# A change to a kernel

A Trainium2 kernel in Tile. Each change is traced through the code before it is run; then its result is given, and at the end why.

## The kernel

This version passes the check below. Parts that the changes do not touch are left out, as marked.

~~~python
import heapq
from contextlib import ExitStack
import concourse.bass as bass
import concourse.tile as tile
from concourse import bass_isa, mybir
from concourse._compat import with_exitstack
from concourse.masks import make_identity
F32 = mybir.dt.float32
BF16 = mybir.dt.bfloat16
U32 = mybir.dt.uint32
AF = mybir.ActivationFunctionType
ALU = mybir.AluOpType
AX = mybir.AxisListType
P = 128
C = 256
NK = C // P
TOK = 4096
NT = TOK // P
CH = 4
NCHUNK = NT // CH
CW = CH * P
G = 32
GC = C // G
ROW = 64
CODES = 1024
CK = 32
HEADS = 4
DH = 32
URGENT = 3000
LAG1, LEN1 = 0.06, 0.7
LAGR = 0.03
# ... lines 32 to 37 stand in the diff
    tc: tile.TileContext,
    x, xT, emb, emb_rows, wf, bf, wg, bg, wh, bh,
    w1, b1, w2, b2, w3, b3,
    w_qkv, w_out, b_out, gamma, beta,
    out,
):
    nc = tc.nc
    nb = x.shape[0]
    ctx.enter_context(nc.allow_non_contiguous_dma(reason="small weight vectors"))
# ... lines 47 to 53 stand in the diff
    wts = ctx.enter_context(tc.tile_pool(name="wts", bufs=1))
    small = ctx.enter_context(tc.tile_pool(name="small", bufs=2))
    dram = ctx.enter_context(tc.tile_pool(name="dram", bufs=2, space=bass.MemoryType.DRAM))
    ps_m = ctx.enter_context(tc.tile_pool(name="ps_m", bufs=4, space=bass.MemoryType.PSUM))
    ps_w = ctx.enter_context(tc.tile_pool(name="ps_w", bufs=2, space=bass.MemoryType.PSUM))
    def bank(name):
        return ps_m.tile([P, 512], F32, tag="pm", name=name)
    def wide(name):
        return ps_w.tile([P, 1024], F32, tag="pw", name=name)
    ident = const.tile([P, P], F32, name="ident")
    make_identity(nc, ident)
    def blocks(name, size, value):
        t = const.tile([P, P], F32, name=name)
# ... lines 67 to 70 left out
            out=v, in_=v, compare_op=ALU.is_ge, fill=0.0, base=0,
            pattern=[[-size, n], [0, size]], channel_multiplier=1,
        )
        nc.gpsimd.affine_select(
            out=v, in_=v, compare_op=ALU.is_ge, fill=0.0, base=size - 1,
            pattern=[[size, n], [0, size]], channel_multiplier=-1,
# ... lines 77 to 84 stand in the diff
    neg_mat = s1p.tile([P, P], F32, tag="t4", name="neg_mat", bufs=5)
    nc.vector.memset(neg_mat, -1.0)
    neg32 = const.tile([P, 32], F32, name="neg32")
    nc.vector.memset(neg32, -1.0)
    half = const.tile([P, 1], F32, name="half")
# ... lines 90 to 95 stand in the diff
    ones3 = const.tile([P, P], BF16, name="ones3")
    nc.gpsimd.memset(ones3, 0.0)
    nc.gpsimd.memset(ones3[0:PARTS, :], 1.0)
    below = const.tile([P, PARTS - 1], F32, name="below")
    nc.gpsimd.memset(below, 1.0)
    nc.gpsimd.affine_select(
# ... lines 102 to 104 left out
    def row_tile(name):
        t = const.tile([P, 2, C], BF16, name=name)
        nc.gpsimd.memset(t, 0.0)
        return t
    h_row, qv_row, x_row = row_tile("h_row"), row_tile("qv_row"), row_tile("x_row")
    def put_row(dst, v, weight, tag, plus=None):
        v3 = small.tile([P, NK, PARTS], F32, tag="v3", name=f"v3_{tag}")
        nc.scalar.copy(v3, v.unsqueeze(2).to_broadcast([P, NK, PARTS]))
        pb = bank(f"prow_{tag}")
        weight(pb[:PARTS, :C], v3, plus)
        row = small.tile([PARTS, C], F32, tag="prow", name=f"row_{tag}", bufs=1)
        nc.scalar.copy(row, pb[:PARTS, :C])
        for n in range(PARTS - 1):
            top = small.tile([PARTS, C], BF16, tag="ptop", name=f"top_{tag}_{n}", bufs=1)
            nc.gpsimd.tensor_copy(top, row)
            off = small.tile([PARTS, C], F32, tag="poff", name=f"off_{tag}_{n}", bufs=1)
            nc.gpsimd.tensor_tensor(off, top, below[0:PARTS, n : n + 1].to_broadcast([PARTS, C]), ALU.mult)
            nc.gpsimd.tensor_tensor(row, row, off, ALU.subtract)
        nc.gpsimd.tensor_copy(dst[0:PARTS, :, :], row.unsqueeze(1).to_broadcast([PARTS, 2, C]))
    def by_weight(w):
        def make(out, v3, plus):
            for k in range(NK):
                nc.tensor.matmul(
                    out, lhsT=v3[:, k, :], rhs=w[:, k, :], start=(k == 0), stop=(plus is None and k == NK - 1),
                    skip_group_check=True,
                )
            for k in range(NK if plus is not None else 0):
                nc.tensor.matmul(
                    out[:, k * P : (k + 1) * P], lhsT=plus[:, k, :], rhs=ident, start=False, stop=(k == NK - 1),
# ... lines 134 to 136 left out
    def by_identity(out, v3, plus):
        for k in range(NK):
            nc.tensor.matmul(out[:, k * P : (k + 1) * P], lhsT=v3[:, k, :], rhs=ident, start=True, stop=True)
    e_raw = s2p.tile([P, NK, CODES], F32, tag="x0b", name="e_raw", bufs=2)
    nc.sync.dma_start(out=e_raw, in_=emb.rearrange("(k p) n -> p k n", p=P))
    e2 = const.tile([P, NK, CODES], F32, name="e2")
    nc.scalar.mul(e2, e_raw, 2.0)
    e_sq = s2p.tile([P, NK, CODES], F32, tag="x2b", name="e_sq", bufs=2)
    nc.vector.tensor_tensor(e_sq, e_raw, e_raw, ALU.mult)
    ne2 = const.tile([P, CODES], F32, name="ne2")
    for hf in range(2):
        pe = bank(f"pe_{hf}")
# ... lines 149 to 158 left out
    gam = s3p.tile([P, C], F32, tag="v2", name="gam", bufs=4)
    nc.scalar.dma_start(out=gam, in_=gamma.rearrange("(o n) -> o n", o=1).to_broadcast([P, C]))
    def centred(src, name):
        t = const.tile([P, 2, C], F32, name=name)
        nc.scalar.dma_start(out=t[:, 0, :], in_=src)
        m = small.tile([P, 1], F32, tag="cen", name=f"cen_{name}")
        nc.vector.tensor_reduce(m, t[:, 0, :], AX.X, ALU.add)
        nc.vector.tensor_scalar(m, m, -1.0 / C, None, ALU.mult)
        nc.vector.tensor_scalar(t[:, 0, :], t[:, 0, :], m, None, ALU.add)
        nc.vector.tensor_tensor(t[:, 1, :], t[:, 0, :], gam, ALU.mult)
        return t
    wo2 = centred(w_out, "wo2")
    bo2 = centred(b_out.rearrange("(o n) -> o n", o=1).to_broadcast([P, C]), "bo2")
    nc.vector.tensor_scalar(bo2, bo2, float(DH ** 0.5 / HEADS), None, ALU.mult)
    bfg = const.tile([P, 1], F32, name="bfg")
    for n, v in enumerate((bf, bf, bg, bg)):
        nc.scalar.dma_start(out=bfg[n * CK : (n + 1) * CK, :], in_=v.rearrange("(n o) -> n o", o=1))
    bh3 = const.tile([P, NK, PARTS], F32, name="bh3")
    for n in range(PARTS):
        nc.scalar.dma_start(out=bh3[:, :, n], in_=bh.rearrange("(k p) -> p k", p=P))
    one = const.tile([P, 1], F32, name="one")
    nc.vector.memset(one, 1.0)
    bet = const.tile([P, NK], F32, name="bet")
    nc.scalar.dma_start(out=bet, in_=beta.rearrange("(k p) -> p k", p=P))
    wrow_raw = const.tile([P, NK, 4], F32, name="wrow_raw")
    for n, w in enumerate((w1, w2, w3)):
        nc.scalar.dma_start(out=wrow_raw[:, :, n : n + 1], in_=w.rearrange("(k p o) -> p k o", p=P, o=1))
    wrow_n = const.tile([P, NK, P], F32, name="wrow_n")
    nc.vector.memset(wrow_n, 0.0)
    brow = const.tile([P, 1], F32, name="brow")
    nc.vector.memset(brow, 0.0)
    for n, bias in enumerate((b1, b2, b3)):
        for j in range(4):
            col = 32 * j + n
            nc.scalar.dma_start(out=brow[col : col + 1, :], in_=bias.rearrange("(n o) -> n o", o=1))
    attn = []
    for n in range(2):
        t = const.tile([P, CH, P], F32, name=f"attn_{n}")
        nc.vector.memset(t, 0.0)
        attn.append(t)
    m8s = []
    for n in range(4):
        t = const.tile([P, 8], F32, name=f"m8_{n}")
        nc.vector.memset(t, 3.0e38)
        m8s.append(t)
    def stats_tile(kind, name):
        return small.tile([P, NK, NCHUNK, 6], F32, tag=f"gn_st{kind}", name=name, bufs=1)
    def chunk_stats(st, xt, ch):
        for k in range(NK):
            nc.vector.bn_stats(st[:, k, ch, :], xt[:, k, :])
    def gn_finish(st, kind, b):
        tag = f"{kind}_{b}"
        mv = small.tile([P, NK, 2], F32, tag="gn_mv", name=f"mv_{tag}")
        for k in range(NK):
            nc.vector.bn_aggr(mv[:, k, :], st[:, k, :, :].rearrange("p c s -> p (c s)"))
# ... lines 214 to 220 stand in the diff
        nc.tensor.matmul(pv[:, 0:NK], lhsT=gmat, rhs=mv[:, :, 1], start=True, stop=False)
        nc.tensor.matmul(pv[:, 0:NK], lhsT=gmat, rhs=d2, start=False, stop=True)
# ... lines 223 to 229 stand in the diff
        return scale, nmean, nbias
    def scaled(t, scale, engine):
        for k in range(NK):
            v = t[:, k]
            if engine is nc.scalar:
                nc.scalar.activation(v, v, AF.Copy, scale=scale[:, k : k + 1])
            else:
                engine.tensor_scalar(v, v, scale[:, k : k + 1], None, ALU.mult)
    norm0 = {}
    def stats0(b):
# ... lines 240 to 242 left out
        for ch in range(NCHUNK):
            xt = xb.tile([P, NK, CW], F32, tag="xb", name=f"xs_{tag}_{ch}")
            nc.sync.dma_start(out=xt, in_=src[:, :, ch * CW : (ch + 1) * CW])
            chunk_stats(st, xt, ch)
            yield 1.5
        with tc.high_priority(offset=URGENT):
            norm0[b] = gn_finish(st, "n0", b)
        yield 2
    x1_d, norm1 = {}, {}
    def stage1(b):
        tag = f"s1_{b}"
        scale, _, nbias = norm0.pop(b)
        src = xT[b].rearrange("(k p) n -> p k n", p=P)
        tok = x[b].rearrange("(t p) c -> p t c", p=P)
        xt, xc, xn, nx2, pxt = {}, {}, {}, {}, {}
        def load(ch):
            xt[ch] = xa.tile([P, NK, CW], F32, tag="xa", name=f"xt_{tag}_{ch}")
            nc.sync.dma_start(out=xt[ch], in_=src[:, :, ch * CW : (ch + 1) * CW])
        def tokens(ch):
            xc[ch] = s1p.tile([P, CH, C], F32, tag="xc", name=f"xc_{tag}_{ch}")
            nc.sync.dma_start(out=xc[ch], in_=tok[:, ch * CH : (ch + 1) * CH, :])
        def norm(ch):
            xn[ch] = s1p.tile([P, NK, CW], F32, tag="xn", name=f"xn_{tag}_{ch}")
            sq = s1p.tile([P, NK, CW], F32, tag="t4", name=f"sq_{tag}_{ch}", bufs=5)
            for k in range(NK):
                nc.scalar.activation(
                    xn[ch][:, k, :], xt[ch][:, k, :], AF.Identity, bias=nbias[:, k : k + 1], scale=scale[:, k : k + 1]
                )
                nc.scalar.activation(
                    sq[:, k, :], xt[ch][:, k, :], AF.Square, bias=nbias[:, k : k + 1], scale=scale[:, k : k + 1]
                )
            px = bank(f"px_{tag}_{ch}")
            for t in range(CH):
                for k in range(NK):
                    nc.tensor.matmul(
                        px[32 * t : 32 * t + 32, :P], lhsT=neg32, rhs=sq[:, k, t * P : (t + 1) * P],
                        start=(k == 0), stop=(k == NK - 1),
                    )
            xrow = small.tile([P, P], F32, tag="xrow", name=f"xrow_{tag}_{ch}", bufs=1)
            nc.scalar.copy(xrow, px[:, :P])
            pxt[ch] = bank(f"pxt_{tag}_{ch}")
            nc.tensor.transpose(pxt[ch][:, :P], xrow, ident)
        def norm_rows(ch):
            px = pxt.pop(ch)
            nx2[ch] = small.tile([P, CH], F32, tag="x2", name=f"nx2_{tag}_{ch}")
            nc.vector.tensor_copy(nx2[ch], px[:, :P].rearrange("p (t n) -> p t n", n=32)[:, :, 0])
        st1 = stats_tile(1, f"st1_{tag}")
        x1_d[b] = []
        def back(ch):
            for k in range(NK):
                pt = bank(f"pt_{tag}_{ch}_{k}")
                for t in range(CH):
                    nc.tensor.transpose(
                        pt[:, t * P : (t + 1) * P], xc[ch][:, t, k * P : (k + 1) * P], ident
                    )
# ... lines 298 to 304 stand in the diff
        norm(0)
        norm_rows(0)
        tokens(0)
        yield 4
        for ch in range(NCHUNK):
            for t in range(CH):
                T = ch * CH + t
                nn = s1p.tile([P, CODES], F32, tag="t4", name=f"nn_{tag}_{T}", bufs=5)
                nc.scalar.activation(nn, ne2, AF.Identity, bias=nx2[ch][:, t : t + 1])
                pd = wide(f"pd_{tag}_{T}")
                for hf in range(2):
                    cols = slice(hf * 512, (hf + 1) * 512)
                    for k in range(NK):
                        nc.tensor.matmul(
                            pd[:, cols], lhsT=xn[ch][:, k, t * P : (t + 1) * P], rhs=e2[:, k, cols],
                            start=(k == 0), stop=(k == NK - 1),
                        )
                nd = s1p.tile([P, CODES], F32, tag="t4", name=f"nd_{tag}_{T}", bufs=5)
                m8 = m8s[T % 4]
                nc.vector.tensor_tensor_reduce(
                    out=nd, in0=pd, in1=nn, scale=1.0, scalar=-3.0e38, op0=ALU.add, op1=ALU.max,
                    accum_out=m8[:, 0:1],
                )
                i8 = small.tile([P, 8], U32, tag="i8", name=f"i8_{tag}_{T}", bufs=4)
                nc.vector.max_index(i8, m8, nd)
                nc.gpsimd.indirect_dma_start(
                    out=xc[ch][:, t, :], out_offset=None,
                    in_=emb_rows, in_offset=bass.IndirectOffsetOnAxis(ap=i8[:, 0:1], axis=0),
                    compute_op=ALU.add,
                )
                yield 4
                if t == 1:
                    if ch + 1 < NCHUNK:
                        norm(ch + 1)
                        yield 2
                if t == 2:
                    if ch + 1 < NCHUNK:
                        norm_rows(ch + 1)
# ... lines 343 to 348 stand in the diff
                        load(ch + 2)
        back(NCHUNK - 1)
        with tc.high_priority(offset=URGENT):
            norm1[b] = gn_finish(st1, "n1", b)
        yield 3
    x2_d, norm2 = {}, {}
    def layer1(b):
        tag = f"l1_{b}"
        scale, nmean, _ = norm1.pop(b)
        x1 = x1_d.pop(b)
        wfg_n = wts.tile([P, NK, 2 * CK], F32, tag="wfg_n", name=f"wfg_{tag}")
        load_wfg(wfg_n)
        wh_n = wts.tile([P, NK, C], F32, tag="wh_n", name=f"wh_{tag}")
        nc.sync.dma_start(out=wh_n, in_=wh.rearrange("(k p) n -> p k n", p=P))
        xt = {}
        def load(ch):
            xt[ch] = xm.tile([P, NK, CW], F32, tag="xm", name=f"xt_{tag}_{ch}")
            nc.sync.dma_start(out=xt[ch], in_=x1[ch])
        load(0)
        load(1)
        with tc.high_priority(offset=URGENT):
            scaled(wfg_n, scale, nc.scalar)
            scaled(wh_n, scale, nc.vector)
            pb = bank(f"pb_{tag}")
            for n in range(4):
                for k in range(NK):
                    nc.tensor.matmul(
                        pb[n * CK : (n + 1) * CK, 0:1], lhsT=wfg_n[:, k, (n // 2) * CK : (n // 2 + 1) * CK],
                        rhs=nmean[:, k : k + 1], start=(k == 0), stop=(k == NK - 1),
                    )
            bfg_n = small.tile([P, 1], F32, tag="bfg_n", name=f"bfg_{tag}")
            nc.scalar.activation(bfg_n, pb[:, 0:1], AF.Identity, bias=bfg)
            put_row(h_row, nmean, by_weight(wh_n), f"h_{tag}", plus=bh3)
        yield 5
        hs = {}
        st2 = stats_tile(2, f"st2_{tag}")
        def attend(ch):
            X = xt[ch]
            pfg = bank(f"pfg_{tag}_{ch}")
            HW = CW // 2
            for k in range(NK):
                for n in range(4):
                    nc.tensor.matmul(
                        pfg[n * CK : (n + 1) * CK, :HW], lhsT=wfg_n[:, k, (n // 2) * CK : (n // 2 + 1) * CK],
                        rhs=X[:, k, (n % 2) * HW : (n % 2 + 1) * HW], start=(k == 0), stop=(k == NK - 1),
                    )
            fg = s1p.tile([2 * CK, 2, HW], F32, tag="t4", name=f"fg_{tag}_{ch}", bufs=5)
            for n in range(2):
                part = slice(2 * n * CK, 2 * (n + 1) * CK)
                nc.scalar.activation(fg[:, n, :], pfg[part, :HW], AF.Identity, bias=bfg_n[part, :])
            ph = wide(f"ph_{tag}_{ch}").rearrange("p (t c) -> p t c", c=C)
            for t in range(CH):
                for k in range(NK):
                    nc.tensor.matmul(
                        ph[:, t, :], lhsT=X[:, k, t * P : (t + 1) * P], rhs=wh_n[:, k, :],
                        start=(t % 2 == 0 and k == 0), stop=False, skip_group_check=True,
                    )
                if t % 2 == 1:
                    nc.tensor.matmul(
                        ph[:, t - 1 : t + 1, :], lhsT=ones3, rhs=h_row, start=False, stop=True, skip_group_check=True
# ... lines 409 to 414 stand in the diff
                part = slice(n * CK, (n + 1) * CK)
                for t in range(2):
                    cols = slice(t * P, (t + 1) * P)
                    nc.tensor.matmul(psc[:, t, :], lhsT=fg[part, 1, cols], rhs=fg[part, 0, cols], start=True, stop=True)
                for r in range(2):
                    rows = slice(r * ROW, (r + 1) * ROW)
                    nc.scalar.activation(at[rows, 2 * n : 2 * n + 2, rows], psc[rows, 0:2, rows], AF.Tanh, scale=0.5)
            for r in range(2):
                rows = slice(r * ROW, (r + 1) * ROW)
                nc.scalar.activation(at[rows, :, rows], at[rows, :, rows], AF.Identity, scale=0.5, bias=half[rows, :])
        x2_d[b] = []
        def mix(ch):
            at = attn[ch % 2]
            po = wide(f"po_{tag}_{ch}").rearrange("p (k n) -> p k n", k=NK)
            for t in range(CH):
                for k in range(NK):
                    nc.tensor.matmul(
                        po[:, k, t * P : (t + 1) * P], lhsT=hs[ch][:, t, k * P : (k + 1) * P], rhs=at[:, t, :],
                        start=True, stop=True,
# ... lines 434 to 452 stand in the diff
    gates_d, rows_d = {}, {}
    def rows2(b):
        tag = f"r2_{b}"
        scale, nmean, _ = norm2[b]
        with tc.high_priority(offset=URGENT):
            pb = bank(f"pbr_{tag}")
            for k in range(NK):
                nc.scalar.activation(
                    wrow_n[:, k, :].rearrange("p (j n) -> p j n", n=32)[:, :, 0:3],
                    wrow_raw[:, k : k + 1, 0:3].to_broadcast([P, 4, 3]), AF.Copy, scale=scale[:, k : k + 1],
                )
            for k in range(NK):
                nc.tensor.matmul(
                    pb[:, 0:1], lhsT=wrow_n[:, k, :], rhs=nmean[:, k : k + 1], start=(k == 0), stop=(k == NK - 1)
# ... lines 467 to 473 stand in the diff
            for j in range(4):
                xt = xb.tile([P, NK, CW], F32, tag="xb", name=f"xr_{tag}_{h}_{j}")
                nc.sync.dma_start(out=xt, in_=x2_d[b][4 * h + j])
                part = slice(32 * j, 32 * j + 32)
                for k in range(NK):
                    nc.tensor.matmul(
                        pr[part, :], lhsT=wrow_n[:, k, part], rhs=xt[:, k, :], start=(k == 0), stop=(k == NK - 1)
                    )
# ... lines 482 to 489 stand in the diff
            nc.vector.tensor_copy(
                x01[:, 16 * h : 16 * h + 16, :].rearrange("p (j t) n -> p j t n", t=CH),
# ... lines 492 to 502 stand in the diff
        ab = small.tile([P, 2], F32, tag="ab", name=f"ab_{tag}", bufs=1)
        nc.gpsimd.partition_all_reduce(ab, ext, P, bass_isa.ReduceOp.max)
        nmax = small.tile([P, NT], F32, tag="nmax", name=f"nmax_{tag}", bufs=1)
        nc.vector.tensor_scalar(nmax, x01[:, :, 1], ab[:, 0:1], -1.0, ALU.mult, ALU.mult)
# ... lines 507 to 550 stand in the diff
        scale, nmean, _ = norm2.pop(b)
        gd, x2 = gates_d.pop(b), x2_d.pop(b)
        st3 = stats_tile(3, f"st3_{tag}")
        xm_ = small.tile([P, NK], F32, tag="xm", name=f"xm_{tag}")
# ... lines 555 to 561 stand in the diff
                out=gb,
                in_=gd[ch * CH : (ch + 1) * CH, :].rearrange("t p -> (t p)").rearrange("(o n) -> o n", o=1)
                .to_broadcast([P, CW]),
            )
            for k in range(NK):
                u = s3p.tile([P, CW], F32, tag="u2", name=f"u_{tag}_{ch}_{k}")
                nc.scalar.activation(u, gb, AF.Identity, bias=one, scale=scale[:, k : k + 1])
                nc.vector.scalar_tensor_tensor(
# ... lines 570 to 579 stand in the diff
        yield 2
    def stage3(b):
        tag = f"s3_{b}"
        dst = out[b].rearrange("(t p) c -> p t c", p=P)
        x3 = x3_d.pop(b)
        scale, nmean, xm_ = norm3.pop(b)
        wk_n = wts.tile([P, NK, P], F32, tag="wk_n", name=f"wk_{tag}")
        nc.sync.dma_start(out=wk_n, in_=w_src[:, :, 1, :])
# ... lines 588 to 594 stand in the diff
            put_row(qv_row, nmean, by_weight(wqv_n), f"qv_{tag}")
        yield 4
        nkm = small.tile([P, NCHUNK], F32, tag="nkm", name=f"nkm_{tag}")
        ks = small.tile([P, NCHUNK], F32, tag="ks", name=f"ks_{tag}")
        al = small.tile([P, NCHUNK], F32, tag="al", name=f"al_{tag}")
        ksum = small.tile([P, 1], F32, tag="ksum", name=f"ksum_{tag}")
        ctxa = wts.tile([P, P], F32, tag="ctxa", name=f"ctx_{tag}")
        qvs, qTs = {}, []
        def queries(ch):
            qv = qvs.pop(ch)
            pq = bank(f"pq_{tag}_{ch}")
            for t in range(CH):
                nc.tensor.transpose(pq[:, t * P : (t + 1) * P], qv[:, t, 0, :], ident)
# ... lines 608 to 614 stand in the diff
            nc.sync.dma_start(out=xt, in_=x3[ch])
            pk = bank(f"pk_{tag}_{ch}")
            for k in range(NK):
                nc.tensor.matmul(pk, lhsT=wk_n[:, k, :], rhs=xt[:, k, :], start=(k == 0), stop=(k == NK - 1))
            now = nkm[:, ch : ch + 1]
# ... lines 620 to 626 stand in the diff
            if ch > 0:
                nc.gpsimd.tensor_tensor(ksum, ksum, al[:, ch : ch + 1], ALU.mult)
                nc.gpsimd.tensor_tensor(ksum, ksum, ks[:, ch : ch + 1], ALU.add)
            else:
                nc.gpsimd.tensor_copy(ksum, ks[:, 0:1])
            qv = s3p.tile([P, CH, 2, P], F32, tag="u4", name=f"qv_{tag}_{ch}")
            qvs[ch] = qv
            for pr in range(CH // 2):
                pqv = bank(f"pqv_{tag}_{ch}_{pr}").rearrange("p (j n) -> p j n", j=2)
                for j in range(2):
                    t = 2 * pr + j
                    for k in range(NK):
                        nc.tensor.matmul(
                            pqv[:, j, :], lhsT=xt[:, k, t * P : (t + 1) * P], rhs=wqv_n[:, k, :],
                            start=(j == 0 and k == 0), stop=False, skip_group_check=True,
# ... lines 642 to 653 stand in the diff
            qm = small.tile([P, CH, HEADS], F32, tag="qm", name=f"qm_{tag}_{ch}")
            nc.vector.tensor_reduce(qm, q4, AX.X, ALU.max)
            nc.gpsimd.tensor_tensor(q4, q4, qm.unsqueeze(3).to_broadcast([P, CH, HEADS, DH]), ALU.subtract)
            nc.scalar.activation(qv[:, :, 0, :], qv[:, :, 0, :], AF.Exp)
            qd = small.tile([P, CH, HEADS], F32, tag="qd", name=f"qd_{tag}_{ch}")
            nc.vector.tensor_reduce(qd, q4, AX.X, ALU.add)
            nc.vector.reciprocal(qd, qd)
            nc.gpsimd.tensor_tensor(q4, q4, qd.unsqueeze(3).to_broadcast([P, CH, HEADS, DH]), ALU.mult)
            pc = bank(f"pc_{tag}_{ch}")
            for t in range(CH):
                nc.tensor.matmul(pc[:, :P], lhsT=ek[:, t, :], rhs=qv[:, t, 1, :], start=(t == 0), stop=(t == CH - 1))
            if ch > 0:
                nc.vector.scalar_tensor_tensor(
                    ctxa, ctxa, al[:, ch : ch + 1], pc[:, :P], op0=ALU.mult, op1=ALU.add
# ... lines 668 to 670 left out
            yield 5
        queries(NCHUNK - 1)
        rk = small.tile([P, 1], F32, tag="rk", name=f"rk_{tag}")
        nc.vector.reciprocal(rk, ksum)
        with tc.high_priority(offset=URGENT):
            pt = bank(f"pct_{tag}")
            nc.tensor.transpose(pt[:, :P], ctxa, ident)
            ctx_bd = wts.tile([P, P], F32, tag="ctx_bd", name=f"ctxbd_{tag}")
            nc.vector.tensor_tensor(ctx_bd, pt[:, :P], hmask, ALU.mult)
            pw = bank(f"pw_{tag}")
            nc.tensor.matmul(pw, lhsT=ctx_bd, rhs=wo2, start=True, stop=True)
            wctx = wts.tile([P, 2, C], F32, tag="wctx", name=f"wctx_{tag}")
# ... lines 683 to 725 stand in the diff
        free[stage] = start + length
        tasks.append((start, length, gen, total))
        return start + length
    for b in range(nb):
        left = nb - 1 - b
# ... lines 731 to 741 stand in the diff
    heapq.heapify(queue)
    while queue:
        now, n = heapq.heappop(queue)
        _, length, gen, total = tasks[n]
        step = next(gen, None)
        if step is not None:
            heapq.heappush(queue, (now + length * step / total, n))
# ... lines 749 to 752 left out
):
    import numpy as np
    import concourse.bacc as bacc
    from concourse.bass_utils import run_bass_kernel_spmd
    x = np.asarray(x)
    emb = np.asarray(L0_conv_embeddings)
    given = [
        ("x", x.reshape(x.shape[0], TOK, C)),
        ("xT", x.reshape(x.shape[0], TOK, C).transpose(0, 2, 1)),
        ("emb", emb),
        ("emb_rows", emb.T),
# ... lines 764 to 772 left out
    for name, a in given:
        a = np.ascontiguousarray(a)
        arrays[f"in_{name}"] = a
        args.append(nc.dram_tensor(f"in_{name}", a.shape, mybir.dt.from_np(a.dtype), kind="ExternalInput").ap())
    o = nc.dram_tensor("out_0", (x.shape[0], TOK, C), F32, kind="ExternalOutput").ap()
# ... lines 778 to 781 left out
~~~

## The check

Each version is built for the chip and then run in the instruction-level simulator with its race detector on. The run must end, and the outputs must be finite and agree with the reference within bounds. A version can fail by a data race, a semaphore race, a deadlock, NaN or inf, wrong values, a read of memory that it has not written, or a refusal by the build. The simulator fills memory that was never written with NaN and refuses most reads of bytes that still belong to an earlier tile. Tile gives a tile its slot at its first write; tiles of one tag take their slots in the order in which the code first writes them, while other ready work may be reordered; a deadlock over slots is found when the kernel is built.

## Change 1, to the kernel above

~~~diff
--- before.py
+++ after.py
@@ -32,6 +32,7 @@
 LAG2 = 0.17
 LAG3, LENG = 0.06, 0.8
 LAG4 = 0.04
+LEN3 = {0: 0.4, 1: 0.33, 2: 0.37}
 @with_exitstack
 def kernel_body(
     ctx: ExitStack,
@@ -47,7 +48,8 @@
     const = ctx.enter_context(tc.tile_pool(name="const", bufs=1))
     xa = ctx.enter_context(tc.tile_pool(name="xa", bufs=3))
     xm = ctx.enter_context(tc.tile_pool(name="xm", bufs=3))
-    xb = ctx.enter_context(tc.tile_pool(name="xb", bufs=5))
+    xb = ctx.enter_context(tc.tile_pool(name="xb", bufs=3))
+    xg = ctx.enter_context(tc.tile_pool(name="xg", bufs=2))
     s1p = ctx.enter_context(tc.tile_pool(name="s1p", bufs=2))
     s2p = ctx.enter_context(tc.tile_pool(name="s2p", bufs=1))
     s3p = ctx.enter_context(tc.tile_pool(name="s3p", bufs=2))
@@ -77,8 +79,6 @@
         )
         return t
     gmat = blocks("gmat", GC, 1.0 / GC)
-    ngmat = const.tile([P, P], F32, name="ngmat")
-    nc.vector.tensor_scalar(ngmat, gmat, -1.0, None, ALU.mult)
     dmat = const.tile([P, P], F32, name="dmat")
     nc.vector.tensor_tensor(dmat, ident, gmat, ALU.subtract)
     hmask = blocks("hmask", DH, 1.0)
@@ -90,6 +90,8 @@
     nc.vector.memset(half, 0.5)
     mhalf = const.tile([P, 4], F32, name="mhalf")
     nc.vector.memset(mhalf, -0.5)
+    eps3 = const.tile([P, 1], F32, name="eps3")
+    nc.vector.memset(eps3, 1e-3)
     eps5 = const.tile([P, 1], F32, name="eps5")
     nc.vector.memset(eps5, 1e-5)
     PARTS = 3
@@ -214,7 +216,7 @@
         mean = mv[:, :, 0]
         pg = bank(f"pg_{tag}")
         nc.tensor.matmul(pg[:, 0:NK], lhsT=dmat, rhs=mean, start=True, stop=True)
-        nc.tensor.matmul(pg[:, NK : 2 * NK], lhsT=ngmat, rhs=mean, start=True, stop=True)
+        nc.tensor.matmul(pg[:, NK : 2 * NK], lhsT=gmat, rhs=mean, start=True, stop=True)
         d2 = small.tile([P, NK], F32, tag="gn_d", name=f"d_{tag}")
         nc.scalar.activation(d2, pg[:, 0:NK], AF.Square)
         pv = bank(f"pv_{tag}")
@@ -223,7 +225,7 @@
         scale = small.tile([P, NK], F32, tag=f"gn_s{kind}", name=f"s_{tag}", bufs=3)
         nc.scalar.activation(scale, pv[:, 0:NK], AF.Identity, bias=eps5)
         nmean = small.tile([P, NK], F32, tag=f"gn_nm{kind}", name=f"nm_{tag}", bufs=3)
-        nc.scalar.copy(nmean, pg[:, NK : 2 * NK])
+        nc.scalar.activation(nmean, pg[:, NK : 2 * NK], AF.Copy, scale=-1.0)
         nc.gpsimd.tensor_tensor(scale, scale, mhalf[:, 0:NK], ALU.pow)
         nbias = small.tile([P, NK], F32, tag=f"gn_nb{kind}", name=f"nb_{tag}", bufs=3)
         nc.gpsimd.tensor_tensor(nbias, nmean, scale, ALU.mult)
@@ -298,7 +300,7 @@
                 nc.scalar.copy(xt[ch][:, k, :], pt)
             chunk_stats(st1, xt[ch], ch)
             d = dram.tile([P, NK, CW], F32, tag=f"x1_{ch}", name=f"x1_{tag}_{ch}")
-            nc.sync.dma_start(out=d, in_=xt.pop(ch))
+            nc.scalar.dma_start(out=d, in_=xt.pop(ch))
             x1_d[b].append(d)
         load(0)
         load(1)
@@ -343,6 +345,7 @@
                     if ch > 0:
                         back(ch - 1)
                         yield 2
+                if t == 3:
                     if ch + 1 < NCHUNK:
                         tokens(ch + 1)
                     if ch + 2 < NCHUNK:
@@ -409,6 +412,7 @@
                     )
             hs[ch] = s1p.tile([P, CH, C], F32, tag="h", name=f"h_{tag}_{ch}")
             nc.scalar.copy(hs[ch], ph)
+            yield 5
             at = attn[ch % 2]
             for n in range(2):
                 psc = bank(f"psc_{tag}_{ch}_{n}").rearrange("p (t i) -> p t i", i=P)
@@ -434,19 +438,23 @@
                     )
             nc.vector.tensor_tensor(xt[ch], po, xt[ch], ALU.add)
             chunk_stats(st2, xt[ch], ch)
-            d = dram.tile([P, NK, CW], F32, tag=f"x2_{ch}", name=f"x2_{tag}_{ch}", bufs=4)
-            nc.sync.dma_start(out=d, in_=xt[ch])
-            x2_d[b].append(d)
             if ch + 2 < NCHUNK:
                 load(ch + 2)
-        attend(0)
-        yield 6
+        def store(ch):
+            d = dram.tile([P, NK, CW], F32, tag=f"x2_{ch}", name=f"x2_{tag}_{ch}", bufs=4)
+            nc.sync.dma_start(out=d, in_=xt.pop(ch))
+            x2_d[b].append(d)
+        yield from attend(0)
+        yield 2
         for ch in range(NCHUNK):
+            if ch > 0:
+                store(ch - 1)
             if ch + 1 < NCHUNK:
-                attend(ch + 1)
-                yield 6
+                yield from attend(ch + 1)
+                yield 2
             mix(ch)
-            yield 4
+            yield 3
+        store(NCHUNK - 1)
         with tc.high_priority(offset=URGENT):
             norm2[b] = gn_finish(st2, "n2", b)
         yield 2
@@ -467,7 +475,7 @@
                 )
             brow_n = small.tile([P, 1], F32, tag="brow_n", name=f"brow_{tag}")
             nc.scalar.activation(brow_n, pb[:, 0:1], AF.Identity, bias=brow)
-        x01 = small.tile([P, NT, 2], F32, tag="x01", name=f"x01_{tag}", bufs=3)
+        x01 = small.tile([P, NT, 2], F32, tag="x01", name=f"x01_{tag}", bufs=2)
         rd = dram.tile([3, 2, 4, CW], F32, tag="rows", name=f"rows_{tag}", bufs=3)
         for h in range(2):
             pr = bank(f"pr_{tag}_{h}")
@@ -482,8 +490,7 @@
             rows = s1p.tile([P, CW], F32, tag="t4", name=f"rows_{tag}_{h}", bufs=5)
             nc.scalar.activation(rows, pr, AF.Identity, bias=brow_n)
             for n in range(3):
-                for j in range(4):
-                    nc.sync.dma_start(out=rd[n : n + 1, h, j, :], in_=rows[32 * j + n : 32 * j + n + 1, :])
+                nc.scalar.dma_start(out=rd[n, h], in_=rows[n : n + 97 : 32, :])
             pt = bank(f"prt_{tag}_{h}")
             for t in range(CH):
                 nc.tensor.transpose(pt[:, t * P : (t + 1) * P], rows[:, t * P : (t + 1) * P], ident)
@@ -492,11 +499,18 @@
                 pt.rearrange("p (t j n) -> p j t n", j=4, n=32)[:, :, :, 0:2],
             )
             yield 4
-        rows_d[b] = x01, rd
-    def stage2(b):
+        rows_d[b] = x01, rd, [spread_rows(rd, b, 0)]
+    def spread_rows(rd, b, h):
+        x0b = s2p.tile([P, TOK // 2], F32, tag="x0b", name=f"x0b_{b}_{h}", bufs=2)
+        x2b = s2p.tile([P, TOK // 2], F32, tag="x2b", name=f"x2b_{b}_{h}", bufs=2)
+        for dst, n in ((x0b, 0), (x2b, 2)):
+            nc.sync.dma_start(
+                out=dst, in_=rd[n : n + 1, h, :, :].rearrange("o j n -> o (j n)").to_broadcast([P, TOK // 2])
+            )
+        return x0b, x2b
+    def stage2(b, parts=1):
         tag = f"s2_{b}"
-        HT = TOK // 2
-        x01, rd = rows_d.pop(b)
+        x01, rd, halves = rows_d.pop(b)
         ext = small.tile([P, 2], F32, tag="ext", name=f"ext_{tag}", bufs=1)
         nc.vector.tensor_reduce(ext[:, 0:1], x01[:, :, 0], AX.X, ALU.max)
         nc.vector.tensor_reduce(ext[:, 1:2], x01[:, :, 0], AX.X, ALU.min, negate=True)
@@ -507,44 +521,45 @@
         nc.vector.scalar_tensor_tensor(nmax, x01[:, :, 1], ab[:, 1:2], nmax, op0=ALU.mult, op1=ALU.min)
         den = small.tile([P, 2, NT], F32, tag="den", name=f"den_{tag}", bufs=1)
         num = small.tile([P, 2, NT], F32, tag="num", name=f"num_{tag}", bufs=1)
-        halves = []
-        for h in range(2):
-            x0b = s2p.tile([P, HT], F32, tag="x0b", name=f"x0b_{tag}_{h}", bufs=2)
-            x2b = s2p.tile([P, HT], F32, tag="x2b", name=f"x2b_{tag}_{h}", bufs=2)
-            for dst, n in ((x0b, 0), (x2b, 2)):
-                nc.sync.dma_start(
-                    out=dst, in_=rd[n : n + 1, h, :, :].rearrange("o j n -> o (j n)").to_broadcast([P, HT])
-                )
-            halves.append((x0b, x2b))
+        halves.append(spread_rows(rd, b, 1))
+        gd = dram.tile([NT, P], F32, tag="gate", name=f"gd_{tag}")
+        gates_d[b] = gd
         yield 2
-        for h, (x0b, x2b) in enumerate(halves):
-            for T in range(NT):
-                ex = s2p.tile([P, HT], F32, tag="ex", name=f"ex_{tag}_{h}_{T}", bufs=2)
-                nc.scalar.activation(
-                    ex, x0b, AF.Exp, bias=nmax[:, T : T + 1], scale=x01[:, T, 1:2], accum_out=den[:, h, T : T + 1]
-                )
-                nc.vector.tensor_tensor_reduce(
-                    out=ex, in0=ex, in1=x2b, scale=1.0, scalar=0.0, op0=ALU.mult, op1=ALU.add,
-                    accum_out=num[:, h, T : T + 1],
-                )
-                yield 2.4
-        gate = small.tile([P, NT], F32, tag="gate", name=f"gate_{tag}", bufs=1)
-        nc.vector.tensor_tensor(gate, den[:, 0, :], den[:, 1, :], ALU.add)
-        nc.vector.reciprocal(gate, gate)
-        nsum = small.tile([P, NT], F32, tag="nsum", name=f"nsum_{tag}", bufs=1)
-        nc.vector.tensor_tensor(nsum, num[:, 0, :], num[:, 1, :], ALU.add)
-        nc.vector.tensor_tensor(gate, gate, nsum, ALU.mult)
-        nc.scalar.activation(gate, gate, AF.Exp, scale=-1.0)
-        nc.vector.tensor_scalar(gate, gate, 1.0, None, ALU.add)
-        nc.vector.reciprocal(gate, gate)
-        pg = bank(f"pgt_{tag}")
-        nc.tensor.transpose(pg[:NT, :P], gate, ident)
-        grow = small.tile([NT, P], F32, tag="grow", name=f"grow_{tag}")
-        nc.vector.tensor_copy(grow, pg[:NT, :P])
-        gd = dram.tile([NT, P], F32, tag="gate", name=f"gd_{tag}")
-        nc.sync.dma_start(out=gd, in_=grow)
-        gates_d[b] = gd
-        yield 4
+        rest = gate2(b) if parts > 1 else None
+        for part in range(parts):
+            those = range(part * NT // parts, (part + 1) * NT // parts)
+            for h, (x0b, x2b) in enumerate(halves):
+                for T in those:
+                    ex = s2p.tile([P, TOK // 2], F32, tag="ex", name=f"ex_{tag}_{h}_{T}", bufs=2)
+                    nc.scalar.activation(
+                        ex, x0b, AF.Exp, bias=nmax[:, T : T + 1], scale=x01[:, T, 1:2], accum_out=den[:, h, T : T + 1]
+                    )
+                    nc.vector.tensor_tensor_reduce(
+                        out=ex, in0=ex, in1=x2b, scale=1.0, scalar=0.0, op0=ALU.mult, op1=ALU.add,
+                        accum_out=num[:, h, T : T + 1],
+                    )
+                    yield 2.4
+            n = len(those)
+            cols = slice(those[0], those[0] + n)
+            gate = small.tile([P, NT], F32, tag="gate", name=f"gate_{tag}_{part}", bufs=1)[:, 0:n]
+            nc.vector.tensor_tensor(gate, den[:, 0, cols], den[:, 1, cols], ALU.add)
+            nc.vector.reciprocal(gate, gate)
+            nsum = small.tile([P, NT], F32, tag="nsum", name=f"nsum_{tag}_{part}", bufs=1)[:, 0:n]
+            nc.vector.tensor_tensor(nsum, num[:, 0, cols], num[:, 1, cols], ALU.add)
+            nc.vector.tensor_tensor(gate, gate, nsum, ALU.mult)
+            nc.scalar.activation(gate, gate, AF.Exp, scale=-1.0)
+            nc.vector.tensor_scalar(gate, gate, 1.0, None, ALU.add)
+            nc.vector.reciprocal(gate, gate)
+            pg = bank(f"pgt_{tag}_{part}")
+            nc.tensor.transpose(pg[:n, :P], gate, ident)
+            grow = small.tile([NT, P], F32, tag="grow", name=f"grow_{tag}_{part}", bufs=1)
+            nc.scalar.copy(grow[:n, :], pg[:n, :P])
+            nc.scalar.dma_start(out=gd[cols, :], in_=grow[:n, :])
+            yield 2
+            if rest is not None:
+                yield next(rest)
+        if rest is not None:
+            yield from rest
     x3_d, norm3 = {}, {}
     def gate2(b):
         tag = f"g2_{b}"
@@ -555,7 +570,7 @@
         nc.gpsimd.tensor_tensor(xm_, bet, nmean, ALU.subtract)
         x3 = []
         for ch in range(NCHUNK):
-            xt = xb.tile([P, NK, CW], F32, tag="xb", name=f"xg_{tag}_{ch}")
+            xt = xg.tile([P, NK, CW], F32, tag="xg", name=f"xg_{tag}_{ch}")
             nc.sync.dma_start(out=xt, in_=x2[ch])
             gb = s3p.tile([P, CW], F32, tag="gb", name=f"gb_{tag}_{ch}", bufs=1)
             nc.sync.dma_start(
@@ -570,10 +585,10 @@
                     xt[:, k, :], xt[:, k, :], nmean[:, k : k + 1], u, op0=ALU.add, op1=ALU.mult
                 )
             chunk_stats(st3, xt, ch)
+            yield 4
             d = dram.tile([P, NK, CW], F32, tag=f"x3_{ch}", name=f"x3_{tag}_{ch}", bufs=3)
             nc.sync.dma_start(out=d, in_=xt)
             x3.append(d)
-            yield 4
         with tc.high_priority(offset=URGENT):
             scale, nmean, _ = gn_finish(st3, "n3", b)
         x3_d[b], norm3[b] = x3, (scale, nmean, xm_)
@@ -588,7 +603,6 @@
         wqv_n = wts.tile([P, NK, 2 * P], F32, tag="wqv_n", name=f"wqv_{tag}")
         nc.sync.dma_start(out=wqv_n[:, :, 0:P], in_=w_src[:, :, 0, :])
         nc.sync.dma_start(out=wqv_n[:, :, P:], in_=w_src[:, :, 2, :])
-        put_row(x_row, xm_, by_identity, f"x_{tag}")
         with tc.high_priority(offset=URGENT):
             scaled(wk_n, scale, nc.scalar)
             scaled(wqv_n, scale, nc.vector)
@@ -608,7 +622,7 @@
             qT = s3p.tile([P, CW], F32, tag="v2", name=f"qT_{tag}_{ch}", bufs=4)
             nc.scalar.activation(qT, pq, AF.Copy, scale=float(DH ** -0.5))
             qd_ = dram.tile([P, CW], F32, tag=f"qT_{ch}", name=f"qd_{tag}_{ch}")
-            nc.sync.dma_start(out=qd_, in_=qT)
+            nc.scalar.dma_start(out=qd_, in_=qT)
             qTs.append(qd_)
         for ch in range(NCHUNK):
             xt = xb.tile([P, NK, CW], F32, tag="xb", name=f"xk_{tag}_{ch}")
@@ -620,7 +634,7 @@
             nc.vector.tensor_reduce(now, pk, AX.X, ALU.max, negate=True)
             if ch > 0:
                 last = nkm[:, ch - 1 : ch]
-                nc.gpsimd.tensor_scalar(now, now, last, None, ALU.min)
+                nc.vector.tensor_scalar(now, now, last, None, ALU.min)
                 nc.scalar.activation(al[:, ch : ch + 1], last, AF.Exp, scale=-1.0, bias=now)
             kx = s3p.tile([P, CW], F32, tag="v2", name=f"kx_{tag}_{ch}", bufs=4)
             nc.scalar.activation(kx, pk, AF.Exp, bias=now, accum_out=ks[:, ch : ch + 1])
@@ -642,12 +656,14 @@
                         )
                 nc.tensor.matmul(pqv, lhsT=ones3, rhs=qv_row, start=False, stop=True, skip_group_check=True)
                 nc.scalar.copy(qv[:, 2 * pr : 2 * pr + 2, :, :].rearrange("p j s n -> p j (s n)"), pqv)
+            if ch == 0:
+                put_row(x_row, xm_, by_identity, f"x_{tag}")
+            yield 5
             pkt = bank(f"pkt_{tag}_{ch}")
             for t in range(CH):
                 nc.tensor.transpose(pkt[:, t * P : (t + 1) * P], kx[:, t * P : (t + 1) * P], ident)
             ek = s3p.tile([P, CH, P], F32, tag="v2", name=f"ek_{tag}_{ch}", bufs=4)
             nc.scalar.copy(ek.rearrange("p t d -> p (t d)"), pkt)
-            yield 5
             if ch > 0:
                 queries(ch - 1)
             q4 = qv[:, :, 0, :].rearrange("p t (h d) -> p t h d", d=DH)
@@ -683,43 +699,67 @@
             nc.vector.scalar_tensor_tensor(
                 wctx, pw.rearrange("p (s c) -> p s c", s=2), rk, bo2, op0=ALU.mult, op1=ALU.add
             )
+            pw = bank(f"pwt_{tag}")
+            for k in range(NK):
+                nc.tensor.transpose(pw[:, k * P : (k + 1) * P], wctx[:, 0, k * P : (k + 1) * P], ident)
+            wT = wts.tile([P, NK, P], F32, tag="wT", name=f"wT_{tag}")
+            nc.scalar.copy(wT.rearrange("p k d -> p (k d)"), pw[:, : NK * P])
+            pw = bank(f"pgr_{tag}")
+            for k in range(NK):
+                nc.tensor.matmul(pw[:, :P], lhsT=wT[:, k, :], rhs=wT[:, k, :], start=(k == 0), stop=(k == NK - 1))
+            gram = wts.tile([P, P], F32, tag="gram", name=f"gram_{tag}")
+            nc.scalar.activation(gram, pw[:, :P], AF.Copy, scale=1.0 / C)
         yield 4
+        qs, prods, rss = {}, {}, {}
+        def form(ch):
+            qs[ch] = s3p.tile([P, CW], F32, tag="qo", name=f"qo_{tag}_{ch}")
+            nc.sync.dma_start(out=qs[ch], in_=qTs[ch])
+            pz = bank(f"pz_{tag}_{ch}")
+            nc.tensor.matmul(pz, lhsT=gram, rhs=qs[ch], start=True, stop=True)
+            prods[ch] = s3p.tile([P, CW], F32, tag="v2", name=f"qz_{tag}_{ch}", bufs=4)
+            nc.vector.tensor_tensor(prods[ch], pz, qs[ch], ALU.mult)
+        def variance(ch):
+            prod = prods.pop(ch)
+            pv = bank(f"pvr_{tag}_{ch}")
+            for t in range(CH):
+                nc.tensor.matmul(pv[:, t : t + 1], lhsT=prod[:, t * P : (t + 1) * P], rhs=one, start=True, stop=True)
+            rss[ch] = small.tile([P, CH], F32, tag="ln_rs", name=f"lrs_{tag}_{ch}")
+            nc.scalar.activation(rss[ch], pv[:, 0:CH], AF.Identity, bias=eps3)
+            nc.gpsimd.tensor_tensor(rss[ch], rss[ch], mhalf, ALU.pow)
+        form(0)
+        yield 3
+        variance(0)
+        yield 3
+        before = None
         for ch in range(NCHUNK):
             xt = xb.tile([P, NK, CW], F32, tag="xb", name=f"xo_{tag}_{ch}")
             nc.sync.dma_start(out=xt, in_=x3[ch])
-            qT = s3p.tile([P, CW], F32, tag="qo", name=f"qo_{tag}_{ch}")
-            nc.sync.dma_start(out=qT, in_=qTs[ch])
+            qT, rs = qs.pop(ch), rss.pop(ch)
             y = s3p.tile([P, CH, C], F32, tag="u4", name=f"y_{tag}_{ch}")
             for pr in range(2):
-                ss = small.tile([P, 2], F32, tag="ln_ss", name=f"lss_{tag}_{ch}_{pr}")
-                pos = []
-                for j in range(2):
-                    t = 2 * pr + j
-                    po = bank(f"po_{tag}_{ch}_{t}").rearrange("p (s c) -> p s c", s=2)
-                    nc.tensor.matmul(po, lhsT=qT[:, t * P : (t + 1) * P], rhs=wctx, start=True, stop=True)
-                    nc.scalar.activation(po[:, 0, :], po[:, 0, :], AF.Square, accum_out=ss[:, j : j + 1])
-                    pos.append(po)
-                rs = small.tile([P, 2], F32, tag="ln_rs", name=f"lrs_{tag}_{ch}_{pr}")
-                nc.gpsimd.tensor_scalar(rs, ss, 1.0 / C, 1e-3, ALU.mult, ALU.add)
-                nc.gpsimd.tensor_tensor(rs, rs, mhalf[:, 0:2], ALU.pow)
+                po = bank(f"po_{tag}_{ch}_{pr}").rearrange("p (j c) -> p j c", c=C)
                 px = bank(f"pxo_{tag}_{ch}_{pr}").rearrange("p (j c) -> p j c", c=C)
                 for j in range(2):
                     t = 2 * pr + j
+                    nc.tensor.matmul(
+                        po[:, j, :], lhsT=qT[:, t * P : (t + 1) * P], rhs=wctx[:, 1, :], start=True, stop=True
+                    )
+                    nc.scalar.activation(y[:, t, :], po[:, j, :], AF.Copy, scale=rs[:, t : t + 1])
                     for k in range(NK):
                         nc.tensor.matmul(
                             px[:, j, k * P : (k + 1) * P], lhsT=xt[:, k, t * P : (t + 1) * P], rhs=ident,
                             is_transpose=True, start=(j == 0 and k == 0), stop=False, skip_group_check=True,
                         )
                 nc.tensor.matmul(px, lhsT=ones3, rhs=x_row, start=False, stop=True, skip_group_check=True)
-                xs = s3p.tile([P, 2, C], F32, tag="v2", name=f"xs_{tag}_{ch}_{pr}", bufs=4)
-                nc.scalar.copy(xs, px)
-                for j in range(2):
-                    t = 2 * pr + j
-                    nc.vector.scalar_tensor_tensor(
-                        y[:, t, :], pos[j][:, 1, :], rs[:, j : j + 1], xs[:, j, :], op0=ALU.mult, op1=ALU.add
-                    )
+                two = y[:, 2 * pr : 2 * pr + 2, :]
+                nc.vector.tensor_tensor(two, px, two, ALU.add)
+                if pr == 0 and before is not None:
+                    nc.sync.dma_start(out=dst[:, (ch - 1) * CH : ch * CH, :], in_=before)
+                if ch + 1 < NCHUNK:
+                    (form, variance)[pr](ch + 1)
                 yield 3
-            nc.sync.dma_start(out=dst[:, ch * CH : (ch + 1) * CH, :], in_=y)
+            before = y
+        nc.sync.dma_start(out=dst[:, TOK // P - CH :, :], in_=before)
     tasks, free = [], {}
     def task(stage, ready, length, gen, total):
         start = max(ready, free.get(stage, 0.0))
@@ -731,11 +771,14 @@
         if b > 0:
             tasks.append((b - 0.7, 0.5, stats0(b), 14))
         task("search", b, 1.0, stage1(b), 160)
-        end = task("layer1", b + 1 + LAG1, LEN1 if left and b else 0.35, layer1(b), 90)
+        end = task("layer1", b + 1 + LAG1, LEN1 if left and b else 0.35, layer1(b), 88)
         task("rows", end + LAGR, 0.1, rows2(b), 8)
-        end = task("exps", end + LAG2, 1.0 if left else 0.6, stage2(b), 160)
-        end = task("gate", end + LAG3, 0.15 if left < 2 else LENG, gate2(b), 36)
-        task("layer3", end + LAG4, (0.5, 0.7)[left] if left < 2 else 1.0, stage3(b), 140)
+        if left:
+            end = task("exps", end + LAG2, 1.0, stage2(b), 160)
+            end = task("gate", end + LAG3, 0.15 if left == 1 else LENG, gate2(b), 36)
+        else:
+            end = task("exps", end + LAG2, 0.65, stage2(b, NCHUNK), 200)
+        task("layer3", end + LAG4, LEN3.get(left, 1.0), stage3(b), 160)
     for _ in stats0(0):
         pass
     queue = [(start, n) for n, (start, _, _, _) in enumerate(tasks)]
~~~

### Trace

1. The diff in order.
   - `LEN3`: stage3 task lengths.
   - Pools: `xb` 5 to 3 slots, new `xg` with 2.
   - `ngmat` removed; `nmean` negated by `scale=-1.0`; `eps3` added.
   - stage1: x1 store on the scalar queue; `tokens`/`load` moved to `t == 3`.
   - layer1: `attend` becomes a generator with `yield 5` inside; `store` split from `mix`.
   - rows2: row DMAs `rows[n : n + 97 : 32, :]`; `x01` bufs 3 to 2; `spread_rows` for half 0.
   - stage2: `parts`, with `gate2` nested as `rest`; `gate`/`grow` per part.
   - gate2: `xg` tiles, store after the yield.
   - stage3: `put_row(x_row, ...)` moved, `pkt` after the yield, variance through `gram`, delayed output store.
   - Schedule: the last batch runs `stage2(b, NCHUNK)`; totals altered.

2. `nmean`. dmat = ident - gmat is unchanged, and `pg[:, NK:2*NK]` now holds +gmat·mean, negated on evacuation. The second `start=True` clears bits and not data, as the Trainium skill's PSUM page states, so columns 0:2 survive. `eps3` is memset before any use. Closed.

3. stage1. At ch=0, `tokens(1)` comes at t=3, before T=4 reads `xc[1]`. At ch=3, `back(2)` at t=2 precedes `tokens(4)`, so the two `xc` slots hold 3 and 4. At ch=7 both guards are false. Closed.

4. Does `fg` (tag `t4`, 5 slots), now live across `yield 5`, starve stage1? The pause is 0.7*5/88 = 0.040, or 6.4 of stage1's 160 units, at most T1, norm, T2: nn, nd, sq, nn, nd. Four slots remain, and sq, nn and nd are freed by their own readers. No cycle.

5. layer1 slots. Iteration ch emits `store(ch-1)`, `attend(ch+1)`, then `mix(ch)` with `load(ch+2)`. `xm` then holds ch, ch+1, ch+2 in three slots. ch=7 skips attend and load, and `store(7)` follows. Yields sum to 5+7+49+24+2 = 87 of 88, so norm2 exists before rows2 starts.

6. rows2. `n : n+97 : 32` gives 4 partitions (2, 34, 66, 98 for n=2), matching `rd[n, h]` of [4, CW]. The step is in dim 0 of a DMA operand; the one-row rule on the Trainium skill's SBUF page is stated for compute engines. `spread_rows(rd, b, 0)` takes an `x0b` slot after the previous stage2 has emitted its half 0: for the last batch E+0.78 against E+0.66, with E the previous layer1 end. Closed.

7. Stage3 arithmetic. `wT` holds the 128-column blocks of `wctx[:, 0, :]` transposed; `gram` = W·Wᵀ/C; `pz*q` summed against `one` gives the mean square, then +1e-3 and power -0.5. `y(ch)` needs the slot of `y(ch-2)`, whose store is emitted in iteration ch-1 at pr 0. `qo` and `ln_rs` have two slots for ch and ch+1. `two = px + two` has one PSUM input. `x_row` is written at ch 0, before the output loop. Closed.

8. The last batch. `rest = gate2(b) if parts > 1 else None`, then `yield next(rest)` after each part. Can gate2 of the last batch L interleave with gate2 of L-1? With S the end of exps(L-1): exps(L) starts at max(E+0.17, S). For three or more batches E+0.17 = L+1.58 and S = L+1.93; for two, both are 2.58. So exps(L) starts at S. gate(L-1) has left=1, start S+0.06, length 0.15, total 36.

9. Times. One gate(L-1) chunk is 4*0.15/36 = 0.0167. Its chunk bodies come at S+0.060, 0.077, 0.093, 0.110, 0.127, 0.143, 0.160, 0.177, and `gn_finish` at S+0.193. For stage2(L), one unit is 0.65/200 = 0.00325. Part 0: 2 + 8*2.4 + 2 = 23.2 units, so chunk 0 of gate2(L) comes at S+0.075. Each further part adds 4+19.2+2 = 25.2 units: chunk 1 at S+0.157, chunk 2 at S+0.239. The emitted order is thus: L-1 c0, L c0, L-1 c1 to c5, L c1, L-1 c6, c7, finish.

10. Which tags do the two share with too few slots? `stats_tile` gives `tag=f"gn_st{kind}", ... bufs=1`, so `gn_st3` has one slot. L-1 c0's `chunk_stats` takes it, and it frees only after the `bn_aggr` in `gn_finish(st3, "n3", L-1)`. L c0's `chunk_stats` is the first write of the second `gn_st3` tile and must wait for that.

11. Does that wait merely delay L? `xg` has 2 slots. L-1 c0 takes one and L c0 the other. L c0's xt cannot be released before its `bn_stats` reads it, which waits by step 10. L-1 c1 to c5 pass through the remaining slot one by one. Then `xg` of L c1 is first written, in code order ahead of L-1 c6, and takes that slot when c5 is stored. It too must be read by `chunk_stats(st3, xt, 1)` into the unplaced L tile. Both `xg` slots now belong to L.

12. The cycle: L-1 c6 needs an `xg` slot; both are freed only by L's bn_stats; those need the one `gn_st3` slot; that is freed by L-1's `bn_aggr`, which reads the statistics of c6 and c7. Can reordering break it? `xg` tiles are first written in code order, so c6 cannot overtake L c1, and no other instruction releases either tile. Timing slack is ample: L-1 c7 (0.177) is also emitted after L c1 (0.157).

13. Does an unseen value save it? The batch count is not printed; one batch would have no L-1. `LEN3` with keys 0, 1, 2 and a 1.0 default, and `left and b`, point to several. `xb` is a separate pool and does not help.

14. Forecast. Every place before stage2 closes, and the arithmetic holds. The nested gate2 of the last batch overlaps the previous one on a one-slot statistics tag and a two-slot `xg` tag, in an order fixed by the task heap, so the slot wait is expected to close on itself when the kernel is built.

Verdict before the run: it deadlocks (chance of passing: 7 in 100).

### Result

The version deadlocked.

~~~text
DeadlockException: Deadlock detected!
Tile wk_s3_15_41224 (needed by I-41225, InstDMACopy from kernel.py::602) is waiting for a slot of tag 'wk_n' of pool 'wts' (bufs=1); all of that tag's slots are held by wk_s3_14_40094.
Tile wqv_s3_15_41226 (needed by I-41227, InstDMACopy from kernel.py::604) is waiting for a slot of tag 'wqv_n' of pool 'wts' (bufs=1); all of that tag's slots are held by wqv_s3_14_40096.
Tile st3_g2_15_39453 (needed by I-39466, InstBNStats from kernel.py::210) is waiting for a slot of tag 'gn_st3' of pool 'small' (bufs=1); all of that tag's slots are held by st3_g2_14_39394.
Tile xg_g2_14_6_39812 (needed by I-39813, InstDMACopy from kernel.py::574) is waiting for a slot of tag 'xg' of pool 'xg' (bufs=2); all of that tag's slots are held by xg_g2_15_0_39456, xg_g2_15_1_39776.
Tile qo_s3_13_7_39990 (needed by I-39991, InstDMACopy from kernel.py::716) is waiting for a slot of tag 'qo' of pool 's3p' (bufs=2); all of that tag's slots are held by qo_s3_13_5_39863, qo_s3_13_6_39925.
Tile u_g2_14_7_0_39875 (needed by I-39876, InstActivation from kernel.py::583) is waiting for a slot of tag 'u2' of pool 's3p' (bufs=2); all of that tag's slots are held by u_g2_14_6_0_39816, u_g2_14_6_1_39819.
Tile xk_s3_14_0_40129 (needed by I-40130, InstDMACopy from kernel.py::629) is waiting for a slot of tag 'xb' of pool 'xb' (bufs=3); all of that tag's slots are held by xo_s3_13_5_39909, xo_s3_13_6_39974, xo_s3_13_7_40022.
Tile gate_s2_15_3_40261 (needed by I-40262, InstTensorTensor from kernel.py::545) is waiting for a slot of tag 'gate' of pool 'small' (bufs=1); all of that tag's slots are held by gate_s2_15_2_40057.
Tile nsum_s2_15_4_40544 (needed by I-40545, InstTensorTensor from kernel.py::548) is waiting for a slot of tag 'nsum' of pool 'small' (bufs=1); all of that tag's slots are held by nsum_s2_15_3_40264.
If the tiles on a line above must be live at the same time, raise bufs= for their tag or give some of them another tag.
[cut]
~~~

## Trying a fix

Steps 10 to 12 found it: `st3_g2_15` waits for the one `gn_st3` slot of `st3_g2_14`, and `xg_g2_14_6` for both `xg` slots, held by `xg_g2_15_0` and `_1`. The repair must supply separate statistics for the nested gate; batch 15 borrows finished `gn_st1`, costing no space.

~~~diff
--- before.py
+++ after.py
@@ -566,5 +566,5 @@
         scale, nmean, _ = norm2.pop(b)
         gd, x2 = gates_d.pop(b), x2_d.pop(b)
-        st3 = stats_tile(3, f"st3_{tag}")
+        st3 = stats_tile(1 if b == nb - 1 else 3, f"st3_{tag}")
         xm_ = small.tile([P, NK], F32, tag="xm", name=f"xm_{tag}")
         nc.gpsimd.tensor_tensor(xm_, bet, nmean, ALU.subtract)
~~~

Stage1 of batch 15 ends near 16.0; its gate starts near 17.0, so `gn_st1` is free and of equal shape. Each gate then emits the store of its previous chunk before it takes the next `xg` tile: at most one each, two in all. `gb` and `u2` drain in code order, and `xm` has enough slots. No bytes are added. The risk is a hidden fault in the new stage3 or the row DMAs. Chance of passing: 77 in 100.

The patched version passed the check.

The run confirms that separate statistics cure the fault, not only quiet the check; no chip ran it. The interleaving and both `xg` slots stay, and nothing is given up. The borrowed slot does not hang on the times 16.0 and 17.0: `layer1` pops the `norm1[b]` that `stage1` fills after its last statistics, the gate pops the `norm2[b]` that `layer1` fills, and no later batch has a `stage1`. Any schedule that builds therefore emits the last use of `gn_st1` by `stage1` before the gate borrows it. "The repair must supply separate statistics" is too strong: starting the nested chunks after S+0.193 would also do. No other printed place needs mending.

## Why change 1 failed

The deciding rule is the check's: tiles of one tag are first written in code order. Here the task heap fixes that order, and `yield next(rest)` puts the last batch's chunks among those of the batch before it.

In the starting kernel the statistics tag had one slot as well. There each gate ran as its own task, and `free[stage]` started one only after the end of the one before.

On a chip. The build stops while the instructions are being ordered, so no program exists and nothing reaches a chip.

The trace in hindsight. Steps 8 to 12 decided it, and they hold: the overlap, the chunk times, then the pair of slot waits. The order of step 9 is the one that the message shows. Recounting gives the same values: 0.65/200 = 0.00325, 23.2 units = 0.075, 48.4 units = 0.157, and chunk 6 at 0.060+6*0.0167 = 0.160.

Step 13 rested on an unprinted batch count; index 15 in the message settles it at 16. The deadlock left the arithmetic of step 7 untested; the patched version carries the same stage3 and agreed with the reference.

To carry over. When a generator is nested inside another task so that two batches' instances can interleave, compute the emission times and check each shared tag: a one-slot accumulator held until the end, beside a small pool whose tiles free only after writing to it, can close a slot cycle.
